# A change to a kernel

A Trainium2 kernel in raw Bass. Each change is traced through the code before it is run; then its result is given, and at the end why.

## The inputs

The reference program's inputs, by name, type and shape:

~~~text
x: float32 [64, 64, 256]
ctx_512: float32 [64, 64, 64]
L0_xattn_q_norm_w: float32 [256]
L0_xattn_k_norm_w: float32 [64]
L0_xattn_w_out: float32 [256, 256]
L0_ffn_input_ids: int32 [4, 128]
L0_ffn_gate_w: float32 [16, 256]
L0_ffn_gate_b: float32 [16]
L0_ffn_W1: float32 [16, 176, 256]
L0_ffn_W3: float32 [16, 176, 256]
L0_ffn_W2: float32 [16, 256, 176]
L0_ffn_Ws1: float32 [176, 256]
L0_ffn_Ws3: float32 [176, 256]
L0_ffn_Ws2: float32 [256, 176]
~~~

## The kernel

This version passes the check below. Parts that the changes do not touch are left out, as marked.

~~~python
import concourse.bass as bass
from concourse import mybir
from contextlib import ExitStack
RC = {"desc": 0, "tri": 16, "ia": 144, "ib": 160, "rev": 168, "tile": 200, "pos": 232, "blk": 240, "sel": 248}
def xattn_moe_kernel(
    nc: bass.Bass,
    x: bass.AP,
    ctx: bass.AP,
    wq_norm: bass.AP,
    wk_norm: bass.AP,
    w_out: bass.AP,
    gate_w: bass.AP,
    gate_b: bass.AP,
    w13: bass.AP,
    w2: bass.AP,
    ws13: bass.AP,
    ws2: bass.AP,
    const_rope: bass.AP,
    const_attn: bass.AP,
    const_pick: bass.AP,
    const_route: bass.AP,
    out: bass.AP,
):
    f32, bf16, i32 = mybir.dt.float32, mybir.dt.bfloat16, mybir.dt.int32
    ALU = mybir.AluOpType
    ACT = mybir.ActivationFunctionType
    AX = mybir.AxisListType
    P = 128
    TOK, D = x.shape
    TILES = TOK // P
    S = 64
    G, NH, NL, HD = 4, 2, 2, 16
    KV = G * HD
    E = gate_b.shape[-1]
    CAP = 128
    I2 = w13.shape[-1]
    I = I2 // 2
    IA, IB = 112, I - 112
    LN_EPS = 1e-5
    RMS_EPS = 1e-5
    FAR = 8192.0
    BLOCKS = TOK // 512
    LATE = 3
    WRING = 4
    with ExitStack() as ctx_all:
        def keep(stack, name, shape, dt):
            return stack.enter_context(nc.sbuf_tensor(name, shape, dt))
        def sem(name):
            return ctx_all.enter_context(nc.semaphore(name))
        z_rows = nc.dram_tensor("z_rows", [TOK, D], f32).ap()
        X = keep(ctx_all, "X", [P, TILES, D], f32)
        ZT = keep(ctx_all, "ZT", [P, 2, TOK], f32)
        ident = keep(ctx_all, "ident", [P, P], f32)
        GW = keep(ctx_all, "GW", [P, 2, 32], f32)
# ... lines 55 to 58 left out
        C = keep(at, "C", [P, TILES, KV], f32)
# ... lines 60 to 68 left out
        WO = keep(at, "WO", [P, NL, D], f32)
# ... lines 70 to 78 left out
        XH = keep(at, "XH", [P, 2, 2, D], f32)
        KH = keep(at, "KH", [P, 2, 2, P], f32)
        rp = keep(at, "rp", [P, 2, 3 * P], f32)
        QKT = keep(at, "QKT", [P, 2, 3, P], f32)
        KBD = keep(at, "KBD", [P, 2, 2, G * S], f32)
        QA = keep(at, "QA", [P, 2, NH, 2, P], bf16)
        KA = keep(at, "KA", [P, 2, 2, G * S], bf16)
        MX = keep(at, "MX", [P, 2, 16], bf16)
        MM = keep(at, "MM", [80, 2, P], bf16)
        PT = keep(at, "PT", [P, 2, NH, 2, 2, P], f32)
        VBD = keep(at, "VBD", [P, 2, 2, 2, 2, HD], f32)
        logsum = keep(at, "logsum", [P, 2 * P], f32)
        rsum = keep(at, "rsum", [P, 2 * P], f32)
        OT = keep(at, "OT", [P, 2, NL, 2, S], f32)
        Z = keep(at, "Z", [P, 2, D], f32)
        at.close()
        ff = ctx_all.enter_context(ExitStack())
        GA = keep(ff, "GA", [P, 2, 512], f32)
        UA = keep(ff, "UA", [P, 2, 512], f32)
        H = keep(ff, "H", [P, 2, 2, 512], f32)
        DS = keep(ff, "DS", [P, 2, 2, 512], f32)
        OUTB = keep(ff, "OUTB", [P, 2, 2, 512], f32)
        LS = keep(ff, "LS", [P, 2, 512], f32)
        GB = keep(ff, "GB", [P, E], f32)
        RW = [keep(ff, f"RW{i}", [P, TILES * E], f32) for i in range(7)]
        RS = [keep(ff, f"RS{i}", [P, TILES], f32) for i in range(4)]
        MB = keep(ff, "MB", [P, TILES * E], bf16)
# ... lines 106 to 110 left out
        HT = TILES // 4
        HN = HT * 2
        NV = 5
        OA = keep(ff, "OA", [P, 2, HN, 16, 8], bf16)
        OBE = keep(ff, "OBE", [P, HN, 8, 8], bf16)
        OBV = keep(ff, "OBV", [P, 2, HN, NV, 64], bf16)
# ... lines 117 to 129 left out
        XG = keep(ff, "XG", [P, WRING, D], f32)
        XE = keep(ff, "XE", [P, 2, 2, P], f32)
        SE = keep(ff, "SE", [P, 2, 2, P], f32)
        HE = keep(ff, "HE", [P, 2, 2, P], f32)
        YE = keep(ff, "YE", [P, WRING, D], f32)
        PS = ctx_all.enter_context(nc.psum_tensor("PS", [P, 8, 512], f32))
        B = [PS[:, i, :] for i in range(8)]
        plain_ps, swap_ps, max_ps, sc_ps, pv_ps, mix_ps = B[0], B[1], (B[2], B[3]), (B[4], B[5]), B[6], B[7]
        mixb = mix_ps[:, 256:320].bitcast(bf16)
        x_in = [sem(f"x_in{i}") for i in range(4)]
        rope_in, attc_in, wout_in, ws_in, rc_in = (sem(n) for n in ("rope_in", "attc_in", "wout_in", "ws_in", "rc_in"))
        v_in = [sem(f"v_in{i}") for i in range(2)]
        zero_done, setup_pool = sem("zero_done"), sem("setup_pool")
        const_b, tables = sem("const_b"), sem("tables")
        stats_done, aggr_done, var_done = sem("stats_done"), sem("aggr_done"), sem("var_done")
        veps_done = sem("veps_done")
        rstd_done, xhat_done, khat_done = sem("rstd_done"), sem("xhat_done"), sem("khat_done")
        shift_done, swap_done = sem("shift_done"), sem("swap_done")
        qk_transposed, roped, qkt_done = sem("qk_transposed"), sem("roped"), sem("qkt_done")
        kbd_done = [sem(f"kbd_done{b}") for b in range(2)]
        ka_done, qa_done, max_scored, max_done = sem("ka_done"), sem("qa_done"), sem("max_scored"), sem("max_done")
        max_transposed, mm_done, scored, probs_done = sem("max_transposed"), sem("mm_done"), sem("scored"), sem("probs_done")
        pv_done, log_done, rsum_done, ot_done = sem("pv_done"), sem("log_done"), sem("rsum_done"), sem("ot_done")
        projected, x1_done, z_stats, z_aggr, z_var = sem("projected"), sem("x1_done"), sem("z_stats"), sem("z_aggr"), sem("z_var")
        z_done, z_transposed, zt_done = sem("z_done"), sem("z_transposed"), sem("zt_done")
        z_stored = [sem(f"z_stored{i}") for i in range(2)]
        def after(eng, s, n):
            if not isinstance(n, int) or n > 0:
                eng.wait_ge(s, n)
        FIRST, LOOP0, LOOP1, LAST = -2, 8, 30, TILES + 7
        X_CHUNKS = [(0, 1), (1, 4), (4, 8), (8, TILES)]
        def pipeline(eng, body):
            for t in range(FIRST, LOOP0):
                body(t, t % 2, t // 2)
            with eng.Fori(0, (LOOP1 - LOOP0) // 2) as i:
                for p in range(2):
                    body(i * 2 + (LOOP0 + p), p, i + LOOP0 // 2)
            for t in range(LOOP1, LAST):
                body(t, t % 2, t // 2)
        def active(t, lag):
            return not isinstance(t, int) or 0 <= t - lag < TILES
        def x_loaded(eng, t, lag):
            if isinstance(t, int):
                for c, (lo, _) in enumerate(X_CHUNKS):
                    if t - lag == lo:
                        eng.wait_ge(x_in[c], 32)
        def key_blocks(eng, u, q, b):
            eng.wait_ge(qkt_done, u + 1)
            after(eng, scored, u - 1)
            after(eng, ka_done, u - 1)
            eng.tensor_tensor(KBD[:, q, b, :].rearrange("p (g k) -> p g k", g=G),
                              QKT[:, q, NL, b * S:(b + 1) * S].unsqueeze(1).to_broadcast([P, G, S]),
                              kmask[:, :].unsqueeze(2).to_broadcast([P, G, S]), ALU.mult).then_inc(kbd_done[b], 1)
        xe_ps, ge_ps, ye_bank = (B[6], B[7]), (B[5], B[0]), (B[1], B[2])
        block = ctx_all.enter_context(nc.Block())
        lg_done, ls_done, lt_done, l_done = sem("lg_done"), sem("ls_done"), sem("lt_done"), sem("l_done")
        rt = sem("rt")
        exp_done, ln_done, sqrt_done = sem("exp_done"), sem("ln_done"), sem("sqrt_done")
        mask_done, prefix_done, cnt_done = sem("mask_done"), sem("prefix_done"), sem("cnt_done")
        hot_done, dispatched, lay_done, listed, lists_done = (
            sem("hot_done"), sem("dispatched"), sem("lay_done"), sem("listed"), sem("lists_done"))
        gu_done, silu_done, h_done, dn_done, dn_copied, res_done, late_res_done = (
            sem("gu_done"), sem("silu_done"), sem("h_done"), sem("dn_done"), sem("dn_copied"), sem("res_done"),
            sem("late_res_done"))
        res_stored = [sem(f"res_stored{i}") for i in range(2)]
        w_in = [sem(f"w_in{i}") for i in range(WRING)]
        xg_in = [sem(f"xg_in{i}") for i in range(WRING)]
        xe_t, xe_done, ge_done, se_done, he_done, ye_ps, ye_done = (
            sem("xe_t"), sem("xe_done"), sem("ge_done"), sem("se_done"), sem("he_done"), sem("ye_ps"), sem("ye_done"))
        added = sem("added")
        ctx_v = ctx.rearrange("(n k) (gp g2 d) -> n k gp g2 d", k=S, gp=2, g2=2)
        @block.sync
        def _(sp):
            x_v = x.rearrange("(n p) c -> p n c", p=P)
            c_v = ctx.rearrange("(n p) c -> p n c", p=P)
            def load_x(c):
                lo, hi = X_CHUNKS[c]
                sp.dma_start(C[:, lo:hi, :], c_v[:, lo:hi, :]).then_inc(x_in[c], 16)
                sp.dma_start(X[:, lo:hi, :], x_v[:, lo:hi, :]).then_inc(x_in[c], 16)
            load_x(0)
            sp.dma_start(ident[:, :], const_rope[:, 0:P]).then_inc(rope_in, 16)
            sp.dma_start(ropec[:, :, :], const_rope[:, P:3 * P].rearrange("p (a b) -> p a b", a=2)).then_inc(rope_in, 16)
            sp.dma_start(kmask[:, :], const_rope[:, 3 * P:3 * P + G]).then_inc(rope_in, 16)
            sp.dma_start(wqn[:, :, :], wq_norm).then_inc(rope_in, 16)
            sp.dma_start(wkn[:, :], wk_norm).then_inc(rope_in, 16)
            load_x(1)
            sp.dma_start(attc[:, :], const_attn).then_inc(attc_in, 16)
            sp.dma_start(pickf[:, :], const_pick).then_inc(attc_in, 16)
            load_x(2)
            sp.dma_start(WO[:, :, :], w_out).then_inc(wout_in, 16)
            load_x(3)
            sp.dma_start(rc[:, :], const_route).then_inc(rc_in, 16)
            sp.dma_start(WS13[:, :, :], ws13).then_inc(ws_in, 16)
            sp.dma_start(WS2[0:IA, 0, :], ws2[0:IA, :]).then_inc(ws_in, 16)
            sp.dma_start(WS2[0:IB, 1, :], ws2[IA:I, :]).then_inc(ws_in, 16)
            sp.dma_start(GW[:, :, 0:E], gate_w).then_inc(ws_in, 16)
            def body(t, p, i2):
                if active(t, 2):
                    u, q = t - 2, p
                    if isinstance(t, int) and t == 2:
                        sp.wait_ge(zero_done, 1)
                    after(sp, pv_done, u - 1)
                    for g2 in range(2):
                        for b in range(2):
                            sp.dma_start(VBD[g2 * S:(g2 + 1) * S, q, b, :, g2, :],
                                         ctx_v[u * 2 + b, :, :, g2, :]).then_inc(v_in[q], 16)
                if active(t, 6):
                    u, q = t - 6, p
                    sp.wait_ge(z_done, u + 1)
                    sp.dma_start(z_rows[bass.ds(u * P, P), :] if not isinstance(u, int) else z_rows[u * P:(u + 1) * P, :],
                                 Z[:, q, :]).then_inc(z_stored[q], 16)
            pipeline(sp, body)
            sp.wait_ge(zt_done, TILES)
            sp.wait_ge(z_stored[0], 16 * (TILES // 2))
            sp.wait_ge(z_stored[1], 16 * (TILES // 2))
            sp.dma_start(GB[:, :], gate_b.to_broadcast([P, E])).then_inc(rc_in, 16)
            def load_w(e, r):
                sp.dma_start(W13[:, r, :, :], w13[e, :, :, :]).then_inc(w_in[r], 16)
                sp.dma_start(W2[0:IA, r, 0, :], w2[e, 0:IA, :]).then_inc(w_in[r], 16)
                sp.dma_start(W2[0:IB, r, 1, :], w2[e, IA:I, :]).then_inc(w_in[r], 16)
            for e in range(WRING):
                load_w(e, e)
            out_v = out.rearrange("(n j p) c -> n p j c", j=2, p=P)
            def store_res(n, k):
                sp.dma_start(out_v[n * 2 + k, :, :, :], OUTB[:, 0, k, :].rearrange("p (j c) -> p j c", j=2)).then_inc(res_stored[k], 16)
            with sp.Fori(0, BLOCKS - LATE) as n:
                for k in range(2):
                    sp.wait_ge(res_done, n * 2 + (k + 1))
                    store_res(n, k)
            for n in range(LATE):
                for k in range(2):
                    sp.wait_ge(late_res_done, n * 2 + (k + 1))
                    store_res(BLOCKS - LATE + n, k)
            with sp.Fori(0, E // WRING - 1) as n:
                for r in range(WRING):
                    sp.wait_ge(ye_ps, n * WRING + (r + 1))
                    load_w(n * WRING + (WRING + r), r)
        @block.gpsimd
        def _(pool):
            pool.memset(VBD[:, :, :, :, :, :], 0.0).then_inc(zero_done, 1)
            pool.memset(GW[:, :, E:2 * E], 0.0).then_inc(zero_done, 1)
            pool.memset(neghalf[:, :], -0.5).then_inc(setup_pool, 1)
            pool.memset(zero[:, :], 0.0).then_inc(setup_pool, 1)
            pool.wait_ge(setup_pool, 2)
            def body(t, p, i2):
                if active(t, 1):
                    key_blocks(pool, t - 1, (p + 1) % 2, 1)
                if active(t, -1):
                    u, q = t + 1, (p + 1) % 2
                    pool.wait_ge(xhat_done, u + 1)
                    after(pool, qk_transposed, u - 1)
                    xs = XH[:, q, 0, :].rearrange("p (n h d) -> p n h d", h=2, d=8)
                    hs = XH[:, q, 1, :].rearrange("p (n h d) -> p n h d", h=2, d=8)
                    for h in range(2):
                        pool.tensor_tensor(hs[:, :, 1 - h, :], xs[:, :, h, :], zero[:, :].unsqueeze(1).to_broadcast([P, 16, 8]), ALU.add).then_inc(swap_done, 1)
                lo = 0 if active(t, -2) else 2
                hi = 3 if active(t, 6) else 2
                if lo < hi:
                    q = (p + 1) % 2
                    if lo == 0:
                        pool.wait_ge(var_done, (t + 3) * 3)
                    if hi == 3:
                        pool.wait_ge(z_var, (t - 5) * 2)
                    after(pool, z_done, t - 7)
                    pool.tensor_tensor(rstd[:, q, lo:hi], var_in[:, q, lo:hi], neghalf[:, lo:hi], ALU.pow).then_inc(rstd_done, 1)
                    pool.wait_ge(rstd_done, t + 3)
                    pool.tensor_tensor(shift[:, q, lo:hi], negmean[:, q, lo:hi], rstd[:, q, lo:hi], ALU.mult).then_inc(shift_done, 1)
                if active(t, 0):
                    u, q = t, p
                    pool.wait_ge(roped, (u + 1) * 2)
                    after(pool, scored, u - 1)
                    after(pool, qa_done, (u - 1) * 2)
                    after(pool, kbd_done[0], u - 1)
                    pool.tensor_tensor(QKT[:, q, :, :].rearrange("p a b -> p (a b)"), rp[:, 0, :], rp[:, 1, :], ALU.add).then_inc(qkt_done, 1)
            pipeline(pool, body)
            def block_h(m, q):
                pool.wait_ge(silu_done, m * 4 + 4)
                after(pool, dn_done, m - 1)
                pool.tensor_tensor(H[0:IA, q, 0, :], GA[0:IA, 0, :], UA[0:IA, 0, :], ALU.mult).then_inc(h_done, 1)
                pool.tensor_tensor(H[0:IB, q, 1, :], GA[0:IB, 1, :], UA[0:IB, 1, :], ALU.mult).then_inc(h_done, 1)
            def block_res(m, first):
                for k in range(2):
                    pool.wait_ge(dn_copied, m * 2 + (k + 1))
                    if not first:
                        pool.wait_ge(res_stored[k], m * 16)
                    pool.tensor_tensor(OUTB[:, 0, k, :].rearrange("p (j c) -> p j c", j=2),
                                       DS[:, 0, k, :].rearrange("p (j c) -> p j c", j=2),
                                       X[:, bass.ds(m * 4 + 2 * k, 2), :] if not isinstance(m, int) else X[:, m * 4 + 2 * k:m * 4 + 2 * k + 2, :],
                                       ALU.add).then_inc(res_done, 1)
            pool.wait_ge(zt_done, TILES)
            for k in range(2):
                pool.wait_ge(z_stored[k], 16 * (TILES // 2))
            block_h(0, 0)
            block_h(1, 1)
            block_res(0, True)
            with pool.Fori(0, BLOCKS // 2 - 2) as n:
                for k in range(2):
                    block_h(n * 2 + (2 + k), k)
                    block_res(n * 2 + (1 + k), False)
            def gather(e):
                if e >= WRING:
                    pool.wait_ge(xe_t, e - WRING + 1)
                pool.indirect_dma_start(out=XG[:, e % WRING, :], out_offset=None, in_=z_rows,
                                        in_offset=bass.IndirectOffsetOnAxis(ap=idx[:, e:e + 1], axis=0)).then_inc(xg_in[e % WRING], 16)
            pool.wait_ge(lists_done, 2)
            pool.wait_ge(z_stored[0], 16 * (TILES // 2))
            pool.wait_ge(z_stored[1], 16 * (TILES // 2))
            for e in range(WRING):
                gather(e)
            block_h(BLOCKS - 2, 0)
            block_h(BLOCKS - 1, 1)
            gather(WRING)
            for k in range(2):
                pool.wait_ge(res_stored[k], 16 * BLOCKS)
            for e in range(E):
                if e and WRING + e < E:
                    gather(WRING + e)
                pool.wait_ge(ye_done, e + 1)
                if e:
                    pool.wait_ge(added, 16 * e)
                pool.indirect_dma_start(out=out, out_offset=bass.IndirectOffsetOnAxis(ap=idx[:, e:e + 1], axis=0),
                                        in_=YE[:, e % WRING, :], in_offset=None, compute_op=ALU.add).then_inc(added, 16)
            pool.wait_ge(added, 16 * E)
        @block.scalar
        def _(act):
            nc.scalar.preload_act_table_set("natural_log_exp_and_others")
            def constants():
                act.wait_ge(rope_in, 80)
                act.activation(identb[:, :], ident[:, :], ACT.Copy).then_inc(const_b, 1)
                act.wait_ge(attc_in, 32)
                act.activation(pick[:, :, :].rearrange("p a b -> p (a b)"), pickf[:, :], ACT.Copy).then_inc(const_b, 1)
                for q in range(2):
                    for b in range(2):
                        act.activation(KA[S:P, q, b, :], attc[S:P, 0:256], ACT.Copy).then_inc(const_b, 1)
                        for nh in range(NH):
                            act.activation(QA[S:P, q, nh, b, :], attc[S:P, 256:384], ACT.Copy).then_inc(const_b, 1)
                    act.activation(MM[0:S, q, :], attc[0:S, 384:512], ACT.Copy).then_inc(const_b, 1)
            def body(t, p, i2):
                if active(t, -1):
                    u, q = t + 1, (p + 1) % 2
                    act.wait_ge(shift_done, t + 2)
                    after(act, qk_transposed, u - 1)
                    after(act, swap_done, (u - 1) * 2)
                    act.activation(XH[:, q, 0, :], X[:, u, :], ACT.Identity, bias=shift[:, p, 0:1], scale=rstd[:, p, 0:1]).then_inc(xhat_done, 1)
                if isinstance(t, int) and t == 0:
                    constants()
                if active(t, 2):
                    u, q = t - 2, p
                    act.wait_ge(max_transposed, u + 1)
                    after(act, scored, u - 1)
                    act.activation(MM[S:S + 16, q, :], mixb[0:16, :], ACT.Copy, scale=-1.0).then_inc(mm_done, 1)
                if active(t, 7):
                    u = t - 7
                    act.wait_ge(z_transposed, u + 1)
                    zt = ZT[:, :, bass.ds(u * P, P)] if not isinstance(u, int) else ZT[:, :, u * P:(u + 1) * P]
                    act.activation(zt, mix_ps[:, 0:2 * P].rearrange("p (a b) -> p a b", a=2), ACT.Copy).then_inc(zt_done, 1)
                if active(t, 1):
# ... lines 387 to 391 left out
                if active(t, 6):
                    u, q = t - 6, p
                    act.wait_ge(shift_done, t + 3)
                    after(act, z_transposed, u - 1)
                    if not isinstance(u, int):
                        act.wait_ge(z_stored[q], (i2 - 3) * 16)
                    elif u >= 2:
                        act.wait_ge(z_stored[q], 16 * (u // 2))
                    act.activation(Z[:, q, :], X[:, u, :], ACT.Identity, bias=shift[:, 1 - q, 2:3], scale=rstd[:, 1 - q, 2:3]).then_inc(z_done, 1)
# ... lines 401 to 428 left out
            def block_silu(m, bank=0):
                act.wait_ge(gu_done, m * 3 + 3)
                after(act, h_done, m * 2)
                act.activation(GA[0:IA, 0, :], B[bank][0:IA, :], ACT.Silu).then_inc(silu_done, 1)
                act.activation(UA[0:IA, 0, :], B[bank + 1][0:IA, :], ACT.Copy).then_inc(silu_done, 1)
                act.activation(GA[0:IB, 1, :], B[bank + 2][0:IB, :], ACT.Silu).then_inc(silu_done, 1)
                act.activation(UA[0:IB, 1, :], B[bank + 2][IB:2 * IB, :], ACT.Copy).then_inc(silu_done, 1)
            def block_dn(m):
                act.wait_ge(dn_done, m + 1)
                after(act, res_done, m * 2)
                for k in range(2):
                    act.activation(DS[:, 0, k, :], B[3 + k][:, :], ACT.Copy).then_inc(dn_copied, 1)
# ... lines 441 to 444 left out
            block_dn(0)
            with act.Fori(0, BLOCKS // 2 - 2) as n:
                for k in range(2):
                    block_silu(n * 2 + (2 + k))
                    block_dn(n * 2 + (1 + k))
            block_silu(BLOCKS - 2)
            block_silu(BLOCKS - 1)
            with act.Fori(0, E // WRING) as n:
                for r in range(WRING):
# ... lines 454 to 458 left out
        def _(pe):
            pe.wait_ge(rope_in, 80)
            def body(t, p, i2):
# ... lines 462 to 471 left out
                def score(nh):
                    u, q = t - 2, p
                    rows = slice(nh * S, (nh + 1) * S)
                    for b in range(2):
                        for gp in range(2):
                            col = (b * 2 + gp) * P
                            pe.matmul(sc_ps[nh][:, col:col + P], KBD[rows, q, b, gp * P:(gp + 1) * P],
                                      QKT[rows, q, 0:NL, b * S:(b + 1) * S], start=(b == 0 and gp == 0), stop=False,
                                      skip_group_check=True)
                if active(t, 2):
                    after(pe, probs_done, t - 2)
                    score(0)
                if (active(t, 7) or active(t, 2)) and active(t, 5):
                    after(pe, x1_done, t - 4)
                if active(t, 7):
# ... lines 487 to 505 left out
                if active(t, 1):
                    u, q = t - 1, (p + 1) % 2
                    if isinstance(t, int) and u == 0:
                        pe.wait_ge(const_b, 16)
                    pe.wait_ge(ka_done, u + 1)
# ... lines 511 to 517 left out
                if active(t, 3):
                    u, q = t - 3, (p + 1) % 2
                    pe.wait_ge(probs_done, u + 1)
                    if isinstance(u, int):
                        pe.wait_ge(v_in[q], 64 * (u // 2 + 1))
                    else:
                        pe.wait_ge(v_in[q], (i2 * 2 - 3 + p - q) * 32 + 64)
                    after(pe, ot_done, u)
# ... lines 526 to 535 left out
                if active(t, 4):
                    u, q = t - 4, p
                    if isinstance(t, int) and u == 0:
                        pe.wait_ge(wout_in, 16)
                    pe.wait_ge(ot_done, u + 1)
# ... lines 541 to 561 left out
            for k in range(2):
# ... lines 563 to 565 left out
                last.then_inc(lt_done, 1)
            def block_gu(m, q, first=0):
                after(pe, silu_done, (m - (m == 1)) * 4)
                cols = slice(m * 512, (m + 1) * 512) if isinstance(m, int) else bass.ds(m * 512, 512)
                for bank, lo, hi in ((0, 0, IA), (1, IA, 2 * IA), (2, 2 * IA, I2)):
                    for c in range(2):
                        last = pe.matmul(B[first + bank][0:hi - lo, :], WS13[:, c, lo:hi], ZT[:, c, cols], start=(c == 0), stop=(c == 1))
                    last.then_inc(gu_done, 1)
            def block_down(m, q):
                pe.wait_ge(h_done, m * 2 + 2)
                if m > BLOCKS - LATE:
                    pe.wait_ge(late_res_done, (m - (BLOCKS - LATE)) * 2)
                else:
                    after(pe, dn_copied, m * 2)
                for j in range(4):
                    o = B[3 + j // 2][:, (j % 2) * D:(j % 2 + 1) * D]
                    pe.matmul(o, H[0:IA, q, 0, j * P:(j + 1) * P], WS2[0:IA, 0, :], start=True, stop=False)
                    last = pe.matmul(o, H[0:IB, q, 1, j * P:(j + 1) * P], WS2[0:IB, 1, :], start=False, stop=True)
                last.then_inc(dn_done, 1)
            def prefix():
                pe.wait_ge(mask_done, 3)
                pe.wait_ge(silu_done, 8)
                pe.matmul(B[5][:, :], trib[:, :], MB[:, :], start=True, stop=False, skip_group_check=True)
                for i in range(TILES - 1):
                    later = B[5][:, (i + 1) * E:TILES * E].rearrange("p (n e) -> p n e", e=E)
                    rep = MB[:, i * E:(i + 1) * E].unsqueeze(1).to_broadcast([P, TILES - 1 - i, E])
                    pe.matmul(later, onesb[:, :], rep, start=False, stop=(i == TILES - 2), skip_group_check=True)
                pe.matmul(B[6][:, :], onesb[:, :], MB[:, :], start=True, stop=True).then_inc(prefix_done, 1)
            def dispatch(c):
                pe.wait_ge(hot_done, c + 1)
                for i in range(HT):
                    for h, bank in ((0, B[7]), (1, B[5])):
                        last = pe.matmul(bank[:, 0:NV * 64], OA[:, c % 2, i * 2 + h, :, :].rearrange("p a e -> p (a e)"),
                                         OBV[:, c % 2, i * 2 + h, :, :].rearrange("p v b -> p (v b)"),
                                         start=(c == 0 and i == 0), stop=(c == 3 and i == HT - 1), skip_group_check=True)
                last.then_inc(dispatched, 1)
            def lists():
                pe.wait_ge(lay_done, 1)
                for hv in range(4):
                    h, v = hv // 2, hv % 2
                    last = pe.matmul(B[6][:, v * E + h * 8:v * E + h * 8 + 8], lay[:, hv, :, :].rearrange("p b a -> p (b a)"),
                                     rc[:, RC["blk"]:RC["blk"] + 8], start=True, stop=True)
                last.then_inc(listed, 1)
            block_gu(0, 0)
            block_gu(1, 1, first=5)
            pe.wait_ge(l_done, 2)
            block_down(0, 0)
# ... lines 613 to 620 left out
            dispatch(1)
            block_gu(5, 1)
            dispatch(2)
            dispatch(3)
            block_down(4, 0)
            lists()
            block_gu(6, 0)
            block_down(5, 1)
            block_gu(7, 1)
            def expert_t(n, r):
                q = r % 2
                pe.wait_ge(xg_in[r], n * 16 + 16)
                e = n * WRING + r
                after(pe, xe_done, e - 1)
                for c in range(2):
                    last = pe.transpose(xe_ps[q][:, c * P:(c + 1) * P], XG[:, r, c * P:(c + 1) * P], ident[:, :])
                last.then_inc(xe_t, 1)
            def expert_gu(n, r):
                q = r % 2
                e = n * WRING + r
                pe.wait_ge(w_in[r], n * 48 + 48)
                pe.wait_ge(xe_done, e + 1)
                after(pe, he_done, (e - 1) * 2)
                for k, (lo, hi) in enumerate(((0, IA), (IA, 2 * IA), (2 * IA, I2))):
                    for c in range(2):
                        last = pe.matmul(ge_ps[q][0:hi - lo, k * P:(k + 1) * P], W13[:, r, c, lo:hi], XE[:, q, c, :],
                                         start=(c == 0), stop=(c == 1))
                last.then_inc(ge_done, 1)
            def expert_down(n, r):
                q = r % 2
                e = n * WRING + r
                pe.wait_ge(he_done, e * 2 + 2)
                after(pe, ye_done, e - 1)
                pe.matmul(ye_bank[q][:, 0:D], HE[0:IA, q, 0, :], W2[0:IA, r, 0, :], start=True, stop=False)
                pe.matmul(ye_bank[q][:, 0:D], HE[0:IB, q, 1, :], W2[0:IB, r, 1, :], start=False, stop=True).then_inc(ye_ps, 1)
            def experts(n):
                for r in range(WRING):
                    if r < WRING - 1:
                        expert_t(n, r + 1)
                    else:
                        expert_t(n + 1, 0) if not (isinstance(n, int) and n == E // WRING - 1) else None
                    if not (isinstance(n, int) and n == 0 and r == 0):
                        expert_gu(n, r)
                    if r > 0:
                        expert_down(n, r - 1)
                    elif not (isinstance(n, int) and n == 0):
                        expert_down(n - 1, WRING - 1)
            expert_t(0, 0)
            block_down(BLOCKS - 2, 0)
            expert_gu(0, 0)
            block_down(BLOCKS - 1, 1)
            experts(0)
            with pe.Fori(1, E // WRING - 1) as n:
                experts(n)
            experts(E // WRING - 1)
            expert_down(E // WRING - 1, WRING - 1)
        @block.vector
        def _(dve):
            dve.wait_ge(rope_in, 80)
            for v in range(2):
                for nl in range(NL):
                    dve.tensor_scalar(ropet[:, v, nl, :], ropec[:, v, :], wqn[:, v, nl:nl + 1], HD ** -0.5, ALU.mult, ALU.mult).then_inc(tables, 1)
                dve.tensor_scalar(ropet[:, v, NL, :], ropec[:, v, :], wkn[:, v:v + 1], None, ALU.mult).then_inc(tables, 1)
            dve.memset(negmean[:, :, :], 0.0).then_inc(tables, 1)
            dve.wait_ge(tables, 7)
            def body(t, p, i2):
                rolled = not isinstance(t, int)
                q = (p + 1) % 2
                def stats_ready():
                    if active(t, -2):
                        dve.wait_ge(stats_done, (t + 3) * 2)
                    if active(t, 6):
                        dve.wait_ge(z_stats, t - 5)
                if active(t, -2):
                    x_loaded(dve, t, -2)
                    dve.bn_stats(stats[:, q, 0, :], X[:, t + 2, :]).then_inc(stats_done, 1)
                    dve.bn_stats(stats[:, q, 1, :], C[:, t + 2, :]).then_inc(stats_done, 1)
                if active(t, 5):
                    u = t - 5
                    dve.wait_ge(projected, u + 1)
                    dve.tensor_tensor(X[:, u, :], X[:, u, :], mix_ps[:, 0:D], ALU.add).then_inc(x1_done, 1)
                if rolled:
                    stats_ready()
                if active(t, 1):
                    key_blocks(dve, t - 1, q, 0)
                if not rolled:
                    stats_ready()
                if active(t, -2):
# ... lines 709 to 736 left out
                if active(t, 5):
                    if not rolled:
                        dve.wait_ge(x1_done, t - 4)
                    dve.bn_stats(stats[:, q, 2, :], X[:, t - 5, :]).then_inc(z_stats, 1)
# ... lines 741 to 762 left out
            N = TILES * E
            step = [0]
            def link(ins):
                step[0] += 1
                ins.then_inc(rt, 1)
                dve.wait_ge(rt, step[0])
            def rcc(name, n):
                return rc[:, RC[name]:RC[name] + n]
            def te(ap):
                return ap.rearrange("p (n e) -> p n e", e=E)
            def per_tile(ap):
                return ap.unsqueeze(2).to_broadcast([P, TILES, E])
            def per_expert(ap):
                return ap.unsqueeze(1).to_broadcast([P, TILES, E])
# ... lines 777 to 781 left out
            L = RW[0]
# ... lines 783 to 811 left out
            M = RW[3]
# ... lines 813 to 836 left out
            link(dve.tensor_tensor(te(low[:, :]), te(no[:, :]), per_expert(cnt[:, :]), ALU.mult))
            link(dve.tensor_tensor(place[:, :], B[5][:, :], off[:, :], ALU.add))
            link(dve.tensor_tensor(low[:, :], place[:, :], low[:, :], ALU.is_lt))
            link(dve.scalar_tensor_tensor(out=place[:, :], in0=low[:, :], scalar=FAR, in1=place[:, :], op0=ALU.mult, op1=ALU.add))
            link(dve.tensor_copy(slot_i[:, :], place[:, :]))
            link(dve.tensor_scalar(ab_i[:, 0, :], slot_i[:, :], 3, None, ALU.logical_shift_right))
            link(dve.tensor_scalar(ab_i[:, 1, :], slot_i[:, :], 7, None, ALU.bitwise_and))
            link(dve.tensor_copy(hib[:, :], ab_i[:, 0, :]))
            link(dve.tensor_copy(lob[:, :], ab_i[:, 1, :]))
            def quarter(t, c, n):
                return t[:, c * HN * 8:(c + 1) * HN * 8].rearrange("p (n e) -> p n e", e=8).unsqueeze(2).to_broadcast([P, HN, n, 8])
            for c in range(4):
                if c >= 2:
                    dve.wait_ge(dispatched, c - 1)
                dve.tensor_tensor(OA[:, c % 2, :, :, :], iat[:, :, :].unsqueeze(1).to_broadcast([P, HN, 16, 8]),
                                  quarter(hib, c, 16), ALU.is_equal)
                link(dve.tensor_tensor(OBE[:, :, :, :], ibt[:, :, :].unsqueeze(1).to_broadcast([P, HN, 8, 8]),
                                       quarter(lob, c, 8), ALU.is_equal))
                for v in range(4):
                    dve.tensor_tensor(OBV[:, c % 2, :, v, :].rearrange("p n (b e) -> p n b e", e=8), OBE[:, :, :, :],
                                      quarter(wv[v], c, 8), ALU.mult)
                dve.tensor_scalar(OBV[:, c % 2, :, 4, :], OBE[:, :, :, :].rearrange("p n b e -> p n (b e)"),
                                  rcc("pos", 1), None, ALU.mult).then_inc(hot_done, 1)
                dve.wait_ge(hot_done, c + 1)
            dve.wait_ge(dispatched, 4)
            for h, bank in ((0, B[7]), (1, B[5])):
                ins = dve.tensor_tensor(dg[:, h, :, :], bank[:, 0:NV * 64].rearrange("p (v e) -> p v e", e=8),
                                        rcc("blk", 8).unsqueeze(1).to_broadcast([P, NV * 8, 8]), ALU.mult)
            link(ins)
            link(dve.tensor_reduce(dv[:, :, :, :].rearrange("p h v b -> p (h v b)"), dg[:, :, :, :].rearrange("p h v e -> p (h v) e"), AX.X, ALU.add))
            drv = dr[:, :, :].rearrange("p (h v) b -> p h v b", v=2)
            dve.scalar_tensor_tensor(out=drv[:, :, 0, :], in0=dv[:, :, 3, :], scalar=float(P), in1=dv[:, :, 4, :], op0=ALU.mult, op1=ALU.add)
            link(dve.tensor_tensor(drv[:, :, 1, :], dv[:, :, 1, :], dv[:, :, 2, :], ALU.add))
            link(dve.tensor_tensor(drv[:, :, 1, :], drv[:, :, 1, :], dv[:, :, 0, :], ALU.add))
            dve.tensor_tensor(lay[:, :, :, :].rearrange("p v b a -> p (v b) a"),
                              dr[:, :, :].rearrange("p v b -> p (v b)").unsqueeze(2).to_broadcast([P, 32, 16]),
                              rcc("sel", 16).unsqueeze(1).to_broadcast([P, 32, 16]), ALU.mult).then_inc(lay_done, 1)
            dve.wait_ge(listed, 1)
            dve.tensor_copy(idx[:, :], B[6][:, 0:E]).then_inc(lists_done, 1)
            dve.tensor_copy(wslot[:, :], B[6][:, E:2 * E]).then_inc(lists_done, 1)
            dve.wait_ge(lists_done, 2)
            def late_res(m):
                dve.wait_ge(dn_done, m + 1)
                for k in range(2):
                    dve.wait_ge(res_stored[k], m * 16)
                    dve.tensor_tensor(OUTB[:, 0, k, :].rearrange("p (j c) -> p j c", j=2),
                                      B[3 + k][:, :].rearrange("p (j c) -> p j c", j=2),
                                      X[:, m * 4 + 2 * k:m * 4 + 2 * k + 2, :], ALU.add).then_inc(late_res_done, 1)
            def xe(e, r):
                q = r % 2
                dve.wait_ge(xe_t, e + 1)
                after(dve, ge_done, e - 1)
                dve.tensor_copy(XE[:, q, :, :].rearrange("p a b -> p (a b)"), xe_ps[q][:, 0:2 * P]).then_inc(xe_done, 1)
            def he(e, r):
                q = r % 2
                dve.wait_ge(se_done, e * 2 + 2)
                after(dve, ye_ps, e - 1)
                dve.tensor_tensor(HE[0:IA, q, 0, :], ge_ps[q][0:IA, P:2 * P], SE[0:IA, q, 0, :], ALU.mult).then_inc(he_done, 1)
                dve.tensor_tensor(HE[0:IB, q, 1, :], ge_ps[q][IB:2 * IB, 2 * P:3 * P], SE[0:IB, q, 1, :], ALU.mult).then_inc(he_done, 1)
            def ye(e, r):
                q = r % 2
                dve.wait_ge(ye_ps, e + 1)
                after(dve, added, (e - WRING + 1) * 16)
                dve.tensor_scalar(YE[:, r, :], ye_bank[q][:, 0:D], wslot[:, bass.ds(e, 1)] if not isinstance(e, int) else wslot[:, e:e + 1], None, ALU.mult).then_inc(ye_done, 1)
            def experts(n, first=False, last=False):
                for r in range(WRING):
                    e = n * WRING + r
                    if not (last and r == WRING - 1):
                        xe(e + 1, (r + 1) % WRING)
                    he(e, r)
                    if not (first and r == 0):
                        ye(e - 1, (r - 1) % WRING)
            late_res(BLOCKS - 3)
            xe(0, 0)
            late_res(BLOCKS - 2)
            late_res(BLOCKS - 1)
            experts(0, first=True)
            with dve.Fori(1, E // WRING - 1) as n:
                experts(n)
            experts(E // WRING - 1, last=True)
            ye(E - 1, WRING - 1)
_INS = ["x", "ctx", "wq_norm", "wk_norm", "w_out", "gate_w", "gate_b", "w13", "w2", "ws13", "ws2",
        "const_rope", "const_attn", "const_pick", "const_route"]
def _constants(np):
    p = np.arange(128)
    pos = np.arange(64)
    inv = (np.float32(1.0) / np.float32(10000.0) ** (np.arange(0, 16, 2, dtype=np.float32) / np.float32(16))).astype(np.float32)
    ang = np.outer(inv[p % 8], np.tile(pos, 2).astype(np.float32)).astype(np.float32)
    sign = np.where(p % 16 < 8, -1.0, 1.0)[:, None]
    kmask = (p[:, None] % 64 // 16 == np.arange(4)[None, :])
    rope = np.concatenate([np.eye(128), np.cos(ang), np.sin(ang) * sign, kmask], 1)
    attn = np.zeros((128, 544))
    j = np.arange(64)[:, None]
    attn[64:, 0:256] = np.tile(np.where(pos[None, :] > j, -1e30, 0.0), (1, 4))
    attn[64:, 256:384] = np.tile(np.eye(64), (1, 2))
    attn[:64, 384:512] = np.tile(np.where(j > pos[None, :], -1e30, 0.0), (1, 2))
    attn[:, 512:544] = p[:, None] // 64 == np.arange(32)[None, :] // 16
    pick = np.zeros((80, 8, 2, 64))
    pick[:64] = np.eye(64)[:, None, None, :]
    for blk in range(8):
        nb, gp = blk // 2, blk % 2
        for g2 in range(2):
            pick[64 + nb * 4 + gp * 2 + g2, blk, g2, :] = 1.0
    route = np.zeros((128, 264))
    tok = np.arange(32)[None, :] * 128 + p[:, None]
    route[:, RC["desc"]:RC["desc"] + 16] = 16 - np.arange(16)
    route[:, RC["tri"]:RC["tri"] + 128] = p[:, None] < p[None, :]
    route[:, RC["ia"]:RC["ia"] + 16] = np.arange(16)
    route[:, RC["ib"]:RC["ib"] + 8] = np.arange(8)
    route[:, RC["rev"]:RC["rev"] + 32] = 127 - tok
    route[:, RC["tile"]:RC["tile"] + 32] = np.arange(32)
    route[:, RC["pos"]] = p
    route[:, RC["blk"]:RC["blk"] + 8] = p[:, None] % 8 == np.arange(8)[None, :]
    route[:, RC["sel"]:RC["sel"] + 16] = p[:, None] // 8 == np.arange(16)[None, :]
    return {"const_rope": rope, "const_attn": attn, "const_pick": pick.reshape(80, 1024), "const_route": route}
def kernel(**inputs):
    import numpy as np
# ... lines 954 to 960 left out
    def rows(w):
        return w[order].reshape(2, 128, -1).transpose(1, 0, 2)
    def gate_up(w1, w3):
        return rows(np.concatenate([w1[:112], w3[:112], w1[112:], w3[112:]], 0).T)
    wq, wk = a["L0_xattn_q_norm_w"], a["L0_xattn_k_norm_w"]
    arrays = {
# ... lines 967 to 969 left out
        "wk_norm": np.stack([np.tile(wk[kv], 2), np.tile(wk[kvswap], 2)], 1),
# ... lines 971 to 981 left out
    for name in _INS:
        v = np.ascontiguousarray(arrays[name])
        feed[name] = v
        args.append(nc.dram_tensor(name, v.shape, mybir.dt.from_np(v.dtype), kind="ExternalInput").ap())
    args.append(nc.dram_tensor("out", (4096, 256), mybir.dt.float32, kind="ExternalOutput").ap())
# ... lines 987 to 991 left out
~~~

## The check

Each version is built for the chip and then run in the instruction-level simulator with its race detector on. The run must end, and the outputs must be finite and agree with the reference within bounds. A version can fail by a data race, a semaphore race, a deadlock, NaN or inf, wrong values, a read of memory that it has not written, or a refusal by the build. The simulator fills memory that was never written with NaN and refuses most reads of bytes that still belong to an earlier tile.

## Change 1, to the kernel above

~~~diff
--- before.py
+++ after.py
@@ -192,6 +192,7 @@
             sem("gu_done"), sem("silu_done"), sem("h_done"), sem("dn_done"), sem("dn_copied"), sem("res_done"),
             sem("late_res_done"))
         res_stored = [sem(f"res_stored{i}") for i in range(2)]
+        late_stored = [sem(f"late_stored{i}") for i in range(LATE)]
         w_in = [sem(f"w_in{i}") for i in range(WRING)]
         xg_in = [sem(f"xg_in{i}") for i in range(WRING)]
         xe_t, xe_done, ge_done, se_done, he_done, ye_ps, ye_done = (
@@ -250,16 +251,16 @@
             for e in range(WRING):
                 load_w(e, e)
             out_v = out.rearrange("(n j p) c -> n p j c", j=2, p=P)
-            def store_res(n, k):
-                sp.dma_start(out_v[n * 2 + k, :, :, :], OUTB[:, 0, k, :].rearrange("p (j c) -> p j c", j=2)).then_inc(res_stored[k], 16)
+            def store_res(n, k, slot, stored):
+                sp.dma_start(out_v[n * 2 + k, :, :, :], OUTB[:, slot, k, :].rearrange("p (j c) -> p j c", j=2)).then_inc(stored, 16)
             with sp.Fori(0, BLOCKS - LATE) as n:
                 for k in range(2):
                     sp.wait_ge(res_done, n * 2 + (k + 1))
-                    store_res(n, k)
+                    store_res(n, k, 0, res_stored[k])
             for n in range(LATE):
                 for k in range(2):
                     sp.wait_ge(late_res_done, n * 2 + (k + 1))
-                    store_res(BLOCKS - LATE + n, k)
+                    store_res(BLOCKS - LATE + n, k, (n + 1) % 2, late_stored[n])
             with sp.Fori(0, E // WRING - 1) as n:
                 for r in range(WRING):
                     sp.wait_ge(ye_ps, n * WRING + (r + 1))
@@ -340,7 +341,9 @@
             block_h(BLOCKS - 1, 1)
             gather(WRING)
             for k in range(2):
-                pool.wait_ge(res_stored[k], 16 * BLOCKS)
+                pool.wait_ge(res_stored[k], 16 * (BLOCKS - LATE))
+            for n in range(LATE):
+                pool.wait_ge(late_stored[n], 32)
             for e in range(E):
                 if e and WRING + e < E:
                     gather(WRING + e)
@@ -659,8 +662,10 @@
                         expert_t(n, r + 1)
                     else:
                         expert_t(n + 1, 0) if not (isinstance(n, int) and n == E // WRING - 1) else None
-                    if not (isinstance(n, int) and n == 0 and r == 0):
-                        expert_gu(n, r)
+                    if isinstance(n, int) and n == 0 and r < 2:
+                        expert_gu(0, 1) if r else expert_down(0, 0)
+                        continue
+                    expert_gu(n, r)
                     if r > 0:
                         expert_down(n, r - 1)
                     elif not (isinstance(n, int) and n == 0):
@@ -875,11 +880,16 @@
             dve.tensor_copy(idx[:, :], B[6][:, 0:E]).then_inc(lists_done, 1)
             dve.tensor_copy(wslot[:, :], B[6][:, E:2 * E]).then_inc(lists_done, 1)
             dve.wait_ge(lists_done, 2)
-            def late_res(m):
+            def late_res(n):
+                m = BLOCKS - LATE + n
                 dve.wait_ge(dn_done, m + 1)
+                if n == 1:
+                    for k in range(2):
+                        dve.wait_ge(res_stored[k], (BLOCKS - LATE) * 16)
+                elif n >= 2:
+                    dve.wait_ge(late_stored[n - 2], 32)
                 for k in range(2):
-                    dve.wait_ge(res_stored[k], m * 16)
-                    dve.tensor_tensor(OUTB[:, 0, k, :].rearrange("p (j c) -> p j c", j=2),
+                    dve.tensor_tensor(OUTB[:, (n + 1) % 2, k, :].rearrange("p (j c) -> p j c", j=2),
                                       B[3 + k][:, :].rearrange("p (j c) -> p j c", j=2),
                                       X[:, m * 4 + 2 * k:m * 4 + 2 * k + 2, :], ALU.add).then_inc(late_res_done, 1)
             def xe(e, r):
@@ -903,13 +913,17 @@
                     e = n * WRING + r
                     if not (last and r == WRING - 1):
                         xe(e + 1, (r + 1) % WRING)
-                    he(e, r)
-                    if not (first and r == 0):
+                    if first and r == 0:
+                        ye(0, 0)
+                    else:
+                        he(e, r)
+                    if not (first and r < 2):
                         ye(e - 1, (r - 1) % WRING)
-            late_res(BLOCKS - 3)
+            late_res(0)
             xe(0, 0)
-            late_res(BLOCKS - 2)
-            late_res(BLOCKS - 1)
+            late_res(1)
+            he(0, 0)
+            late_res(2)
             experts(0, first=True)
             with dve.Fori(1, E // WRING - 1) as n:
                 experts(n)
~~~

### Trace

1. The diff, in order.
 - Semaphores: a new list `late_stored`, `LATE` = 3 entries.
 - SP: `store_res` takes a slot and a semaphore. The loop stores use slot 0 and `res_stored[k]`; the late stores use slot `(n + 1) % 2` and `late_stored[n]`.
 - GPSIMD: the wait before the scatters becomes `res_stored[k]` at 16*(BLOCKS - LATE), plus `late_stored[n]` at 32.
 - TensorE `experts`: for n = 0, r = 0 now issues `expert_down(0, 0)`, and r = 1 issues only `expert_gu(0, 1)` after its transpose.
 - VectorE `late_res(n)`: new slot and new waits.
 - VectorE `experts` and prologue: `he(0, 0)` moves ahead of `late_res(2)`, and `ye(0, 0)` moves to r = 0.

2. Sizes. `const_route` holds 32 tiles and `out` has 4096 rows, so TILES = 32 and BLOCKS = 4096/512 = 8. `GW` has 32 columns filled as 0:E and E:2E, so E = 16. E // WRING = 4: `experts(0)`, a loop over 1 and 2, then `experts(3)`. The Trainium skill's overview gives 256 semaphores per core, of which some are reserved; the printed `sem` calls number roughly 90, so three more fit. `OUTB` is already `[P, 2, 2, 512]`, so slot 1 is within bounds and SBUF does not grow.

3. Does slot 1 of `OUTB` still hold something live when `late_res(0)` writes it? It lies in the region reused after `at.close()`. Its first write follows `dve.wait_ge(dn_done, 6)`. That comes from `block_down(5)`, which waits for `h_done` 12, and GPSIMD issues its first `block_h` only after `zt_done` at TILES and both `z_stored` at 16*16 = 256. The last attention projections feed X, Z and ZT, so readers in that phase lie upstream. No printed line touches slot 1 in the feed-forward phase before this write. That closes the ordering as far as the printed lines show.

4. Late slots by hand.
 - n = 0, m = 5: slot 1, no store wait needed because no earlier store reads slot 1.
 - n = 1, m = 6: slot 0. Its last user is the loop store of block 4. The loop runs 5 trips, adding 16 per trip to `res_stored[k]`, total 80; the wait is (8 - 3)*16 = 80. GPSIMD's write of that slot precedes the store through `res_done`.
 - n = 2, m = 7: slot 1 again, after `late_stored[0]` at 32.
 SP picks slots 1, 0, 1 by the same formula, after `late_res_done` 1 to 6. The output blocks are 5, 6, 7 on both sides.

5. Can `late_stored[n]` at 32 be met early, since two DMAs share it? The skill's DMA page warns about two in-flight DMAs on one semaphore at an intermediate count. Here the semaphore only ever receives 2*16 = 32, and every wait is for 32, so it needs both complete. No wait is placed at 16.

6. Do the scatter-adds still follow every plain store to `out`? GPSIMD waits for `res_stored[0]` and `[1]` at 80, covering blocks 0–4, then `late_stored[0..2]` at 32, covering 5–7. All sixteen stores have landed. The old target of 128 would no longer be reachable, and it was indeed replaced. The other `res_stored` waits are in `block_res(m)` for m = 1 to 4, at most 64, and in `late_res(1)` at 80, still reached.

7. PSUM banks 3 and 4. `block_down(5)` takes the `else` branch with `dn_copied` 10, which ScalarE's copies for m = 0..4 produce. `block_down(6)` waits for `late_res_done` 2 and `block_down(7)` for 4. `late_res(0)` gives 2 and `late_res(1)` gives 4, as before. Removing the old store wait from `late_res(0)` did not order the bank; `dn_done` does.

8. Does `he(0, 0)` before `late_res(2)` make a cycle? The TensorE queue reads: `expert_t(0,0)`, `block_down(6)`, `expert_gu(0,0)`, `block_down(7)`, then `experts(0)`. VectorE: `late_res(0)`, `xe(0)`, `late_res(1)`, `he(0)`, `late_res(2)`.
 - `expert_gu(0,0)` needs `w_in[0]` 48, loaded by SP before the store loops, and `xe_done` 1.
 - `he(0)` needs `se_done` 2, from ScalarE after `ge_done`. ScalarE reaches its expert loop after `block_silu(7)`, which needs `gu_done` 24 (`block_gu(7)`, already ahead in TensorE's queue) and `h_done` 14.
 - `block_h(6)` and `block_h(7)` need `dn_done` 5 and 6, from `block_down(4)` and `(5)`, ahead of those items.
 - `late_res(1)` needs `dn_done` 7 and stores that GPSIMD work for block 4 already released.
 Nothing before `he(0)` needs `late_res(2)`. The body of ScalarE's expert loop is partly left out; its counts are not changed.

9. `experts(0)` on TensorE: t1, down0, t2, gu1, t3, gu2, down1, t4, gu3, down2. VectorE: xe1, ye0, xe2, he1, xe3, he2, ye1, xe4, he3, ye2.
 - down0 needs `he_done` 2, from `he(0)`.
 - ye0 needs `ye_ps` 1, from down0; its `added` count is negative and is skipped.
 - t2 needs `xe_done` 1; gu1 needs `xe_done` 2, and xe1 needs `xe_t` 2.
 - gu2 needs `he_done` 2; down1 needs `he_done` 4, `ye_done` 0.
 - down2 needs `ye_done` 1.
 Entering n = 1: t5, gu4, down3 against xe5, he4, ye3, unchanged. Each expert appears once in each list and each counter advances in expert order.

10. GPSIMD and SP in that stretch: `gather(4)` needs `xe_t` 1, from `expert_t(0,0)`. GPSIMD then waits for late stores, which need `late_res(2)`; that needs `block_h(7)`, already done. t4 needs the already issued `gather(4)`. SP's `load_w(4, 0)` waits for `ye_ps` 1, which follows gu0 and down0 in TensorE order, so W13 and W2 slot 0 are finished.

11. Bank conflicts from the moves. `expert_down(0,0)` writes bank 1, last read by `block_silu(7)`; `block_down(7)` waited for `h_done` 16, which follows `silu_done` 32. `expert_gu(0,1)` writes bank 0 under the same cover. `he(0)` reads bank 5 after both `se_done` increments, while TensorE writes banks 3 and 4, then 7. `expert_gu(0,2)` rewrites bank 5 only after `he_done` 2. `ye(0)` reads bank 1, and down2 rewrites it after `ye_done` 1. The skill's PSUM rule by bank is kept.

12. Legality: `late_res` keeps one PSUM input with X from SBUF, and only the slot changes. `he` is defined before its prologue call, and `wslot` is complete through `lists_done` 2 before `ye(0)`.

13. Weighing: no fault found. The riskiest new access is the write of `OUTB` slot 1 by `late_res(2)`, closed by `dve.wait_ge(late_stored[n - 2], 32)`; next is `he(0, 0)` ahead of `late_res(2)`, whose chain is acyclic. The remaining doubt is in the left-out ScalarE expert lines. The forecast is a pass.

Verdict before the run: it passes the check (chance of passing: 90 in 100).

### Result

The version passed the check.

## Why change 1 passed

A near version failed with a semaphore race:

~~~text
SemaphoreRace: DVE (I-3567) waits for semaphore $174 res_stored0 >= 96, which can be met by SP (I-271) (incremented it to 96) and also by SP (I-275) (incremented it to 112): on hardware the wait may pass after either.
~~~

From that version to this one (the hunks that bear on the fault; 2 others are left out):

~~~diff
--- before.py
+++ after.py
@@ -193,4 +193,5 @@
             sem("late_res_done"))
         res_stored = [sem(f"res_stored{i}") for i in range(2)]
+        late_stored = [sem(f"late_stored{i}") for i in range(LATE)]
         w_in = [sem(f"w_in{i}") for i in range(WRING)]
         xg_in = [sem(f"xg_in{i}") for i in range(WRING)]
@@ -251,15 +252,14 @@
                 load_w(e, e)
             out_v = out.rearrange("(n j p) c -> n p j c", j=2, p=P)
-            def store_res(n, k):
-                slot = n % 2 if isinstance(n, int) else 0
-                sp.dma_start(out_v[n * 2 + k, :, :, :], OUTB[:, slot, k, :].rearrange("p (j c) -> p j c", j=2)).then_inc(res_stored[k], 16)
+            def store_res(n, k, slot, stored):
+                sp.dma_start(out_v[n * 2 + k, :, :, :], OUTB[:, slot, k, :].rearrange("p (j c) -> p j c", j=2)).then_inc(stored, 16)
             with sp.Fori(0, BLOCKS - LATE) as n:
                 for k in range(2):
                     sp.wait_ge(res_done, n * 2 + (k + 1))
-                    store_res(n, k)
+                    store_res(n, k, 0, res_stored[k])
             for n in range(LATE):
                 for k in range(2):
                     sp.wait_ge(late_res_done, n * 2 + (k + 1))
-                    store_res(BLOCKS - LATE + n, k)
+                    store_res(BLOCKS - LATE + n, k, (n + 1) % 2, late_stored[n])
             with sp.Fori(0, E // WRING - 1) as n:
                 for r in range(WRING):
@@ -879,9 +881,14 @@
             dve.tensor_copy(wslot[:, :], B[6][:, E:2 * E]).then_inc(lists_done, 1)
             dve.wait_ge(lists_done, 2)
-            def late_res(m):
+            def late_res(n):
+                m = BLOCKS - LATE + n
                 dve.wait_ge(dn_done, m + 1)
+                if n == 1:
+                    for k in range(2):
+                        dve.wait_ge(res_stored[k], (BLOCKS - LATE) * 16)
+                elif n >= 2:
+                    dve.wait_ge(late_stored[n - 2], 32)
                 for k in range(2):
-                    dve.wait_ge(res_stored[k], (m - 1 if m > BLOCKS - LATE + 1 else BLOCKS - LATE) * 16)
-                    dve.tensor_tensor(OUTB[:, m % 2, k, :].rearrange("p (j c) -> p j c", j=2),
+                    dve.tensor_tensor(OUTB[:, (n + 1) % 2, k, :].rearrange("p (j c) -> p j c", j=2),
                                       B[3 + k][:, :].rearrange("p (j c) -> p j c", j=2),
                                       X[:, m * 4 + 2 * k:m * 4 + 2 * k + 2, :], ALU.add).then_inc(late_res_done, 1)
~~~

The place most easily broken is the reuse of `OUTB` slot 1. Block 5's stores read it, and the add for block 7 rewrites it while block 6's stores may also be in flight. The line that keeps it right is `dve.wait_ge(late_stored[n - 2], 32)`. `late_stored[0]` receives only block 5's two stores, 2*16 = 32, so the wait is met only when both are complete.

In the near version all the late stores incremented `res_stored[k]`. The add for block 6 waited only for 80, so block 6's store could be issued before block 5's had finished. The add for block 7 then waited for (7-1)*16 = 96. The message names that wait and both increments, SP (I-271) to 96 and SP (I-275) to 112; reading them as block 5's and block 6's stores follows from the counts.

The rule comes from the message and from the Trainium skill's DMA page: a later DMA's partial completions can fill a count meant for an earlier one, and the page's advice is one semaphore per in-flight slot. The surviving `res_stored[k]` wait for (8-3)*16 = 80 is that semaphore's final total, so no later store can meet it.

On a chip. No chip run of this version is shown, and a pass in the simulator leaves that open.

The trace in hindsight. Steps 4 and 5 decided it: slots 1, 0, 1 with a separate semaphore per late block, waited on only at its full 32. The counts 80, 32, 24 and the expert order in step 9 recount correctly. Step 5 found the shared-semaphore danger but tested it within one `late_stored[n]`; the near version's message shows it between blocks. Steps 3 and 8 leaned on left-out lines, the attention phase and ScalarE's expert loop; the run settles them for the simulator only.

To carry over. When a change lets a second store be in flight before the first one's completion has been waited for, check that no wait for the first uses a count the second can also advance. A wait is safe where its target is everything that semaphore can have received by then.
